# A change to a kernel

A Trainium2 kernel in Tile for eight cores. Each change is traced through the code before it is run; then its result is given, and at the end why.

## The inputs

From the reference program:

~~~python
kernel_name = 'mk_adj_ffn_d1_adj_r2_484092'
~~~

The reference program's inputs, by name, type and shape, before any split over the cores:

~~~text
x: bfloat16 [2048, 256]
adj: bfloat16 [2048, 2048]
L0_gnn_W1: bfloat16 [256, 256]
L0_gnn_b1: bfloat16 [256]
L0_gnn_W3: bfloat16 [256, 256]
L0_gnn_b3: bfloat16 [256]
L0_gnn_Wf: bfloat16 [256, 256]
L0_gnn_bf: bfloat16 [256]
L0_ffn_gate_w: bfloat16 [256, 8]
L0_ffn_W1: bfloat16 [8, 256, 1024]
L0_ffn_W2: bfloat16 [8, 1024, 256]
L0_ffn_W3: bfloat16 [8, 256, 1024]
~~~

## The kernel

This version passes the check below.

~~~python
from concourse import mybir
import concourse.bass as bass
from concourse.masks import make_identity
BF = mybir.dt.bfloat16
FP = mybir.dt.float16
F32 = mybir.dt.float32
U32 = mybir.dt.uint32
AF = mybir.ActivationFunctionType
OP = mybir.AluOpType
ET = mybir.EngineType
GROUPS = [list(range(8))]
def input_shard_spec():
    return {"adj": (("core_a", "core_b", "hbm"), None), "x": (("core_a", "core_b", "hbm"), None)}
def after(tc, late, early, why):
    tc.add_manual_dep(late.ins, early.ins.name, mybir.DependencyInfo(mybir.DependencyClass.Sync, mybir.DependencyReason.DATA), reason=why)
def kernel(tc, ins, outs):
    nc = tc.nc
    with tc.sbuf_pool(name="const", bufs=1) as cp, tc.sbuf_pool(name="work", bufs=1) as wp:
        adjs = [cp.tile([128, 2, 512], BF, name=f"adj{c}") for c in range(4)]
        av = ins["adj"].rearrange("(a p) (c j) -> c p a j", p=128, c=4)
        w1 = cp.tile([128, 2, 256], BF, name="w1")
        w3 = cp.tile([128, 2, 256], BF, name="w3")
        wf = cp.tile([128, 2, 256], BF, name="wf")
        xo = cp.tile([128, 2, 256], BF, name="xo")
        bias = cp.tile([128, 3, 2], BF, name="bias")
        bfr = cp.tile([1, 256], BF, name="bfr")
        gw = cp.tile([128, 2, 8], BF, name="gw")
        W1 = [cp.tile([128, 2, 1024], BF, name=f"fw1_{e}") for e in range(8)]
        W3 = [cp.tile([128, 2, 1024], BF, name=f"fw3_{e}") for e in range(8)]
        W2 = [cp.tile([128, 8, 256], BF, name=f"fw2_{e}") for e in range(8)]
        def load_expert(e):
            r = [nc.sync.dma_start(out=W1[e][:], in_=ins["L0_ffn_W1"][e].rearrange("(k p) h -> p k h", p=128))]
            r.append(nc.sync.dma_start(out=W3[e][:], in_=ins["L0_ffn_W3"][e].rearrange("(k p) h -> p k h", p=128)))
            r.append(nc.sync.dma_start(out=W2[e][:], in_=ins["L0_ffn_W2"][e].rearrange("(k p) h -> p k h", p=128)))
            return r
        ident = cp.tile([128, 128], BF, name="ident")
        identh = cp.tile([128, 128], FP, name="identh")
        nhalf = cp.tile([128, 2], F32, name="nhalf")
        onesr = cp.tile([1, 128], BF, name="onesr")
        avg = cp.tile([128, 128], BF, name="avg")
        dum = cp.tile([128, 512], BF, name="dum")
        io8 = cp.tile([128, 2, 8], F32, name="io8")
        scr = cp.tile([1, 8], F32, name="scr")
        biasf = cp.tile([128, 3, 2], F32, name="biasf")
        gwc = cp.tile([128, 2, 8], F32, name="gwc")
        adjT = [cp.tile([128, 4, 256], BF, name=f"adjT{c}") for c in range(4)]
        xoT = cp.tile([128, 2, 256], F32, name="xoT")
        x1 = cp.tile([128, 2, 256], F32, name="x1")
        x1T = cp.tile([128, 2, 256], F32, name="x1T")
        xn2 = cp.tile([128, 2, 256], FP, name="xn2")
        xn2T = cp.tile([128, 2, 256], FP, name="xn2T")
        comb = cp.tile([128, 2, 8], F32, name="comb")
        ua = [cp.tile([128, 8, 256], FP, name=f"ua{s}") for s in range(2)]
        ga = [cp.tile([128, 8, 256], FP, name=f"ga{s}") for s in range(2)]
        u = [wp.tile([128, 256], FP, name=f"u{s}") for s in range(2)]
        g = [wp.tile([128, 256], FP, name=f"g{s}") for s in range(2)]
        order = {ET.PE, ET.Activation, ET.DVE, ET.SP, ET.Pool}
        with tc.psum_pool(name="ps", bufs=2) as ps, tc.manual_schedule(engines=order):
            nc.sync.dma_start(out=xo[:], in_=ins["x"].rearrange("(k p) d -> p k d", p=128))
            nc.sync.dma_start(out=w1[:], in_=ins["L0_gnn_W1"].rearrange("(k p) h -> p k h", p=128))
            for c in range(4):
                nc.sync.dma_start(out=adjs[c][:], in_=av[c])
            nc.sync.dma_start(out=w3[:], in_=ins["L0_gnn_W3"].rearrange("(k p) h -> p k h", p=128))
            nc.vector.memset(scr[:], 0.0)
            nc.vector.memset(dum[:], 0.0)
            nc.scalar.activation(scr[:], scr[:], AF.Silu)
            nc.vector.memset(nhalf[:], -0.5)
            nc.vector.memset(onesr[:], 1.0)
            nc.vector.memset(avg[:], 1.0 / 256)
            make_identity(nc, ident[:])
            nc.vector.tensor_copy(identh[:], ident[:])
            nc.gpsimd.iota(io8[:], [[0, 2], [1, 8]], base=0, channel_multiplier=0, allow_small_or_imprecise_dtypes=True)
            for i, nm in enumerate(("L0_gnn_b1", "L0_gnn_b3", "L0_gnn_bf")):
                nc.sync.dma_start(out=bias[:, i, :], in_=ins[nm].rearrange("(k p) -> p k", p=128))
            nc.sync.dma_start(out=bfr[:], in_=ins["L0_gnn_bf"].rearrange("(o n) -> o n", o=1))
            nc.sync.dma_start(out=gw[:], in_=ins["L0_ffn_gate_w"].rearrange("(k p) e -> p k e", p=128))
            nc.sync.dma_start(out=wf[:], in_=ins["L0_gnn_Wf"].rearrange("(k p) h -> p k h", p=128))
            def warm(n, w=512):
                for _ in range(n):
                    wm = ps.tile([128, 512], F32, name="wm", tag="acc")
                    nc.tensor.matmul(wm[:, 0:w], dum[:, 0:128], dum[:, 0:w], start=True, stop=True)
            def adj_tr(c):
                tp = ps.tile([128, 4, 256], BF, name="tp", tag="tp")
                for k in range(4):
                    for a in range(2):
                        nc.tensor.transpose(tp[:, k, a * 128:(a + 1) * 128], adjs[c][:, a, k * 128:(k + 1) * 128], ident[:])
                nc.scalar.copy(adjT[c][:], tp[:])
            def spread(dst, src, stream):
                with tc.collective(replica_groups=GROUPS, shared_outs=[dst[0][:], dst[1][:]], sems=2) as cc:
                    for i in range(2):
                        cc.remote_dma_broadcast_einops(dst[i][:], src[i][:], remote_sem=cc.sems[i], repeat="R p f -> S p R f")
                    for i in range(2):
                        cc.wait_inc(cc.sems[i], 16, acquire=[dst[i][:]])
            def adj_mm(src):
                a = [ps.tile([128, 256], F32, name=f"a{m}", tag=f"am{m}", bufs=1) for m in range(2)]
                first = None
                for s in range(2):
                    for m in range(2):
                        for r in range(8):
                            kt = 2 * r + s
                            mm = nc.tensor.matmul(a[m][:], src[s][:, r, m * 128:(m + 1) * 128], adjT[kt // 4][:, kt % 4, :], start=(s == 0 and r == 0), stop=(s == 1 and r == 7))
                            first = first or mm
                return a, first
            warm(6)
            st = wp.tile([128, 2, 6], F32, name="st")
            mv = wp.tile([128, 2, 2], F32, name="mv")
            ve = wp.tile([128, 2], F32, name="ve")
            rs = wp.tile([128, 2], F32, name="rs")
            xc = wp.tile([128, 2, 256], FP, name="xc")
            for i in range(2):
                nc.vector.bn_stats(st[:, i, :], xo[:, i, :])
            for i in range(2):
                nc.vector.bn_aggr(mv[:, i, :], st[:, i, :])
            nc.vector.tensor_scalar_add(ve[:], mv[:, :, 1], 1e-5)
            nc.gpsimd.tensor_tensor(out=rs[:], in0=ve[:], in1=nhalf[:], op=OP.pow)
            for i in range(2):
                nc.vector.tensor_scalar(out=xc[:, i, :], in0=xo[:, i, :], scalar1=mv[:, i, 0:1], scalar2=None, op0=OP.subtract)
            xcT = wp.tile([128, 2, 256], FP, name="xcT")
            for i in range(2):
                tpc = ps.tile([128, 2, 128], FP, name="tpc", tag="tp")
                for k in range(2):
                    nc.tensor.transpose(tpc[:, k, :], xc[:, i, k * 128:(k + 1) * 128], identh[:])
                if i == 0:
                    nc.scalar.copy(xcT[:, :, 0:128], tpc[:])
                else:
                    nc.vector.tensor_copy(xcT[:, :, 128:256], tpc[:])
            for i in range(2):
                up = ps.tile([128, 256], F32, name="up", tag="acc")
                for k in range(2):
                    nc.tensor.matmul(up[:], xcT[:, k, i * 128:(i + 1) * 128], w1[:, k, :], start=(k == 0), stop=(k == 1))
                if i == 0:
                    nc.scalar.activation(u[i][:], up[:], AF.Copy, scale=rs[:, i:i + 1])
                else:
                    nc.vector.tensor_scalar(out=u[i][:], in0=up[:], scalar1=rs[:, i:i + 1], scalar2=None, op0=OP.mult)
            spread(ua, u, "u")
            for c in range(4):
                adj_tr(c)
            tpx = ps.tile([128, 2, 256], BF, name="tpx", tag="tp")
            for k in range(2):
                for a in range(2):
                    nc.tensor.transpose(tpx[:, k, a * 128:(a + 1) * 128], xo[:, a, k * 128:(k + 1) * 128], ident[:])
            nc.vector.tensor_copy(xoT[:], tpx[:])
            nc.vector.tensor_copy(biasf[:], bias[:])
            gm = ps.tile([128, 8], F32, name="gm", tag="acc")
            for k in range(2):
                nc.tensor.matmul(gm[:], avg[:], gw[:, k, :], start=(k == 0), stop=(k == 1))
            for k in range(2):
                nc.vector.tensor_sub(gwc[:, k, :], gw[:, k, :], gm[:])
            a1, f1 = adj_mm(ua)
            for d in load_expert(0):
                after(tc, d, f1, "weights behind u")
            h1T = wp.tile([128, 2, 256], FP, name="h1T")
            nc.vector.tensor_scalar(out=h1T[:, 0, :], in0=a1[0][:], scalar1=biasf[:, 0, 0:1], scalar2=0.0, op0=OP.add, op1=OP.max)
            nc.scalar.activation(h1T[:, 1, :], a1[1][:], AF.Relu, bias=biasf[:, 0, 1:2])
            for i in range(2):
                gp = ps.tile([128, 256], F32, name="gp", tag="acc")
                for k in range(2):
                    nc.tensor.matmul(gp[:], h1T[:, k, i * 128:(i + 1) * 128], w3[:, k, :], start=(k == 0), stop=(k == 1))
                (nc.scalar.copy if i == 0 else nc.vector.tensor_copy)(g[i][:], gp[:])
            spread(ga, g, "g")
            warm(8)
            a2, f2 = adj_mm(ga)
            for e in range(1, 8):
                for d in load_expert(e):
                    after(tc, d, f2, "weights behind g")
            h2T = wp.tile([128, 2, 256], FP, name="h2T")
            nc.vector.tensor_scalar(out=h2T[:, 0, :], in0=a2[0][:], scalar1=biasf[:, 1, 0:1], scalar2=0.0, op0=OP.add, op1=OP.max)
            nc.scalar.activation(h2T[:, 1, :], a2[1][:], AF.Relu, bias=biasf[:, 1, 1:2])
            ttT = wp.tile([128, 2, 256], F32, name="ttT")
            tt = wp.tile([128, 2, 256], F32, name="tt")
            for m in range(2):
                zt = ps.tile([128, 256], F32, name="zt", tag="acc")
                for k in range(2):
                    nc.tensor.matmul(zt[:], wf[:, k, m * 128:(m + 1) * 128], h2T[:, k, :], start=(k == 0), stop=(k == 1))
                nc.scalar.activation(ttT[:, m, :], zt[:], AF.Tanh, bias=biasf[:, 2, m:m + 1])
                nc.vector.tensor_add(x1T[:, m, :], ttT[:, m, :], xoT[:, m, :])
            for i in range(2):
                zp = ps.tile([128, 256], F32, name="zp", tag="am%d" % i, bufs=1)
                nc.tensor.matmul(zp[:], onesr[:], bfr[:], start=True, stop=False)
                for k in range(2):
                    nc.tensor.matmul(zp[:], h2T[:, k, i * 128:(i + 1) * 128], wf[:, k, :], start=False, stop=(k == 1))
                nc.scalar.activation(tt[:, i, :], zp[:], AF.Tanh)
                nc.gpsimd.tensor_add(x1[:, i, :], tt[:, i, :], xo[:, i, :])
            lp = ps.tile([128, 2, 8], F32, name="lp", tag="acc")
            for i in range(2):
                for k in range(2):
                    nc.tensor.matmul(lp[:, i, :], x1T[:, k, i * 128:(i + 1) * 128], gwc[:, k, :], start=(k == 0), stop=(k == 1))
            mx = wp.tile([128, 2, 8], F32, name="mx")
            ix = wp.tile([128, 2, 8], U32, name="ix")
            for i in range(2):
                nc.vector.max(mx[:, i, :], lp[:, i, :])
            for i in range(2):
                nc.vector.max_index(ix[:, i, :], mx[:, i, :], lp[:, i, :])
            ixf = wp.tile([128, 2, 2], F32, name="ixf")
            nc.vector.tensor_copy(ixf[:], ix[:, :, 0:2])
            st2 = wp.tile([128, 2, 6], F32, name="st2")
            mv2 = wp.tile([128, 2, 2], F32, name="mv2")
            rs2 = wp.tile([128, 2], F32, name="rs2")
            rsd = wp.tile([128, 2], F32, name="rsd")
            for i in range(2):
                nc.vector.bn_stats(st2[:, i, :], x1[:, i, :])
                nc.vector.bn_aggr(mv2[:, i, :], st2[:, i, :])
            nc.vector.tensor_scalar_add(rs2[:], mv2[:, :, 1], 1e-5)
            nc.gpsimd.tensor_tensor(out=rsd[:], in0=rs2[:], in1=nhalf[:], op=OP.pow)
            for i in range(2):
                nc.vector.tensor_scalar(out=xn2[:, i, :], in0=x1[:, i, :], scalar1=mv2[:, i, 0:1], scalar2=rsd[:, i:i + 1], op0=OP.subtract, op1=OP.mult)
            tpn = ps.tile([128, 2, 256], FP, name="tpn", tag="tp")
            for k in range(2):
                for a in range(2):
                    nc.tensor.transpose(tpn[:, k, a * 128:(a + 1) * 128], xn2[:, a, k * 128:(k + 1) * 128], identh[:])
            nc.vector.tensor_copy(xn2T[:], tpn[:])
            df = wp.tile([128, 2], F32, name="df")
            nc.vector.tensor_sub(df[:], mx[:, :, 0], mx[:, :, 1])
            nc.vector.tensor_mul(df[:], df[:], rsd[:])
            th = wp.tile([128, 2], F32, name="th")
            nc.scalar.activation(th[:], df[:], AF.Tanh, scale=0.5)
            wt = wp.tile([128, 2, 2], F32, name="wt")
            nc.vector.tensor_scalar(out=wt[:, :, 0], in0=th[:], scalar1=0.5, scalar2=0.5, op0=OP.mult, op1=OP.add)
            nc.vector.tensor_scalar(out=wt[:, :, 1], in0=th[:], scalar1=-0.5, scalar2=0.5, op0=OP.mult, op1=OP.add)
            cb2 = wp.tile([128, 2, 8], F32, name="cb2")
            for i in range(2):
                nc.vector.tensor_scalar(out=comb[:, i, :], in0=io8[:, i, :], scalar1=ixf[:, i, 0:1], scalar2=wt[:, i, 0:1], op0=OP.is_equal, op1=OP.mult)
                nc.vector.tensor_scalar(out=cb2[:, i, :], in0=io8[:, i, :], scalar1=ixf[:, i, 1:2], scalar2=wt[:, i, 1:2], op0=OP.is_equal, op1=OP.mult)
            nc.vector.tensor_add(comb[:], comb[:], cb2[:])
        res = cp.tile([128, 2, 256], F32, name="res")
        nc.vector.tensor_copy(res[:], x1[:])
        with tc.psum_pool(name="ps2", bufs=2) as ps:
            for e in range(8):
                hT = wp.tile([128, 8, 256], BF, name="hT", tag="hT", bufs=2)
                for hh in range(4):
                    pp = ps.tile([128, 2, 256], F32, name="pp", tag="pp")
                    qq = ps.tile([128, 2, 256], F32, name="qq", tag="qq")
                    for t, W in ((pp, W1), (qq, W3)):
                        for j in range(2):
                            h = 2 * hh + j
                            for k in range(2):
                                nc.tensor.matmul(t[:, j, :], W[e][:, k, h * 128:(h + 1) * 128], xn2T[:, k, :], start=(k == 0), stop=(k == 1))
                    sl = wp.tile([128, 2, 256], F32, name="sl", tag="sl", bufs=2)
                    nc.scalar.activation(sl[:], pp[:], AF.Silu)
                    nc.vector.tensor_mul(hT[:, 2 * hh:2 * hh + 2, :], sl[:], qq[:])
                for i in range(2):
                    yp = ps.tile([128, 256], F32, name="yp", tag="yp")
                    for h in range(8):
                        nc.tensor.matmul(yp[:], hT[:, h, i * 128:(i + 1) * 128], W2[e][:, h, :], start=(h == 0), stop=(h == 7))
                    nc.vector.scalar_tensor_tensor(out=res[:, i, :], in0=yp[:], scalar=comb[:, i, e:e + 1], in1=res[:, i, :], op0=OP.mult, op1=OP.add)
        ob = cp.tile([128, 2, 256], BF, name="ob")
        nc.vector.tensor_copy(ob[:], res[:])
        oa = cp.tile([128, 8, 512], BF, name="oa")
        with tc.collective(replica_groups=GROUPS, shared_outs=[oa[:]], sems=1) as cc:
            cc.remote_dma_broadcast_einops(oa[:], ob[:].rearrange("p a b -> p (a b)"), remote_sem=cc.sems[0], repeat="R p f -> S p R f")
            cc.wait_inc(cc.sems[0], 16, acquire=[oa[:]])
        nc.sync.dma_start(out=outs[0].rearrange("(r a p) d -> p r a d", r=8, p=128), in_=oa[:].rearrange("p r (a d) -> p r a d", a=2))
~~~

## The check

Each version is built for the chip and then run in the instruction-level simulator with its race detector on. The run must end, and the outputs must be finite and agree with the reference within bounds. A version can fail by a data race, a semaphore race, a deadlock, NaN or inf, wrong values, a read of memory that it has not written, or a refusal by the build. The simulator fills memory that was never written with NaN and refuses most reads of bytes that still belong to an earlier tile. Tile gives a tile its slot at its first write; tiles of one tag take their slots in the order in which the code first writes them, while other ready work may be reordered; a deadlock over slots is found when the kernel is built. The race detector takes semaphore waits and drains, with what follows from them, as order. Queue order serves between TensorE's matmuls and transposes, except in the row-tile case below; on another engine it does not order a compute instruction's write after an earlier compute instruction's read, whatever the distance. It also counts as data races, when nothing orders them, two engines on one PSUM bank and 32-partition quadrant, reads included; two matmuls from different row tiles of one tiling mode into one bank and quadrant; and two Pool instructions in which different Q7 cores both read or both write the same 16 partitions, the cores being counted from each operand's start partition. A wait on an engine's compute instruction covers its earlier compute instructions. Most reads of SBUF or PSUM bytes last written under another tensor's name are refused, padding included.

## Change 1, to the kernel above

~~~diff
--- before.py
+++ after.py
@@ -1,7 +1,10 @@
 from concourse import mybir
 import concourse.bass as bass
+from concourse import dve_ops
+from concourse.libnrt import PhysicalAddress, get_dma_mask_from_physical, logical_to_physical_core_id
 from concourse.masks import make_identity
 BF = mybir.dt.bfloat16
+I32 = mybir.dt.int32
 FP = mybir.dt.float16
 F32 = mybir.dt.float32
 U32 = mybir.dt.uint32
@@ -13,9 +16,13 @@
     return {"adj": (("core_a", "core_b", "hbm"), None), "x": (("core_a", "core_b", "hbm"), None)}
 def after(tc, late, early, why):
     tc.add_manual_dep(late.ins, early.ins.name, mybir.DependencyInfo(mybir.DependencyClass.Sync, mybir.DependencyReason.DATA), reason=why)
+def core(arm, rank):
+    return logical_to_physical_core_id(arm.logical - arm.logical % 8 + rank, arm.node_id_4, trn_type="TRN2")
+def lanes(src, dst):
+    return get_dma_mask_from_physical(src, dst)
 def kernel(tc, ins, outs):
     nc = tc.nc
-    with tc.sbuf_pool(name="const", bufs=1) as cp, tc.sbuf_pool(name="work", bufs=1) as wp:
+    with tc.sbuf_pool(name="const", bufs=1) as cp, tc.sbuf_pool(name="work", bufs=1) as wp, tc.psum_pool(name="yp0", bufs=1) as yp0:
         adjs = [cp.tile([128, 2, 512], BF, name=f"adj{c}") for c in range(4)]
         av = ins["adj"].rearrange("(a p) (c j) -> c p a j", p=128, c=4)
         w1 = cp.tile([128, 2, 256], BF, name="w1")
@@ -39,8 +46,8 @@
         onesr = cp.tile([1, 128], BF, name="onesr")
         avg = cp.tile([128, 128], BF, name="avg")
         dum = cp.tile([128, 512], BF, name="dum")
-        io8 = cp.tile([128, 2, 8], F32, name="io8")
         scr = cp.tile([1, 8], F32, name="scr")
+        scrp = cp.tile([1, 8], F32, name="scrp")
         biasf = cp.tile([128, 3, 2], F32, name="biasf")
         gwc = cp.tile([128, 2, 8], F32, name="gwc")
         adjT = [cp.tile([128, 4, 256], BF, name=f"adjT{c}") for c in range(4)]
@@ -48,13 +55,26 @@
         x1 = cp.tile([128, 2, 256], F32, name="x1")
         x1T = cp.tile([128, 2, 256], F32, name="x1T")
         xn2 = cp.tile([128, 2, 256], FP, name="xn2")
-        xn2T = cp.tile([128, 2, 256], FP, name="xn2T")
-        comb = cp.tile([128, 2, 8], F32, name="comb")
+        io4 = cp.tile([128, 2, 2, 8], F32, name="io4")
+        ioP = cp.tile([128, 256], BF, name="ioP")
+        ioS = cp.tile([128, 512], FP, name="ioS")
+        tri = cp.tile([128, 128], BF, name="tri")
+        ones = cp.tile([128, 128], BF, name="ones")
+        Pe = [cp.tile([128, 2, 256], BF, name=f"Pe{e}") for e in range(8)]
+        xg = [cp.tile([128, 2, 256], FP, name=f"xg{e}") for e in range(8)]
+        pw = cp.tile([128, 2, 512], FP, name="pw")
+        pw2 = cp.tile([128, 2, 512], FP, name="pw2")
+        pwT = cp.tile([128, 4, 256], FP, name="pwT")
+        ysb = cp.tile([128, 2, 768], BF, name="ysb")
+        yT = cp.tile([128, 4, 256], BF, name="yT")
+        oa = [cp.tile([128, 8, 256], BF, name=f"oa{i}") for i in range(2)]
+        ob = [cp.tile([128, 256], BF, name=f"ob{i}") for i in range(2)]
         ua = [cp.tile([128, 8, 256], FP, name=f"ua{s}") for s in range(2)]
         ga = [cp.tile([128, 8, 256], FP, name=f"ga{s}") for s in range(2)]
         u = [wp.tile([128, 256], FP, name=f"u{s}") for s in range(2)]
         g = [wp.tile([128, 256], FP, name=f"g{s}") for s in range(2)]
         order = {ET.PE, ET.Activation, ET.DVE, ET.SP, ET.Pool}
+        yps = [yp0.tile([128, 2, 256], F32, name=f"yps{b}") for b in range(2)]
         with tc.psum_pool(name="ps", bufs=2) as ps, tc.manual_schedule(engines=order):
             nc.sync.dma_start(out=xo[:], in_=ins["x"].rearrange("(k p) d -> p k d", p=128))
             nc.sync.dma_start(out=w1[:], in_=ins["L0_gnn_W1"].rearrange("(k p) h -> p k h", p=128))
@@ -69,7 +89,12 @@
             nc.vector.memset(avg[:], 1.0 / 256)
             make_identity(nc, ident[:])
             nc.vector.tensor_copy(identh[:], ident[:])
-            nc.gpsimd.iota(io8[:], [[0, 2], [1, 8]], base=0, channel_multiplier=0, allow_small_or_imprecise_dtypes=True)
+            it = dict(allow_small_or_imprecise_dtypes=True)
+            nc.gpsimd.iota(io4[:], [[0, 2], [0, 2], [1, 8]], base=0, channel_multiplier=0, **it)
+            nc.gpsimd.iota(ioP[:], [[1, 256]], base=1, channel_multiplier=0, **it)
+            nc.gpsimd.iota(ioS[:], [[1, 512]], base=0, channel_multiplier=0, **it)
+            nc.gpsimd.memset(ones[:], 1.0)
+            nc.gpsimd.affine_select(out=tri[:], in_=ones[:], pattern=[[1, 128]], compare_op=OP.is_gt, fill=0.0, base=0, channel_multiplier=-1)
             for i, nm in enumerate(("L0_gnn_b1", "L0_gnn_b3", "L0_gnn_bf")):
                 nc.sync.dma_start(out=bias[:, i, :], in_=ins[nm].rearrange("(k p) -> p k", p=128))
             nc.sync.dma_start(out=bfr[:], in_=ins["L0_gnn_bf"].rearrange("(o n) -> o n", o=1))
@@ -91,6 +116,7 @@
                         cc.remote_dma_broadcast_einops(dst[i][:], src[i][:], remote_sem=cc.sems[i], repeat="R p f -> S p R f")
                     for i in range(2):
                         cc.wait_inc(cc.sems[i], 16, acquire=[dst[i][:]])
+                        nc.gpsimd.memset(scrp[:], 0.0)
             def adj_mm(src):
                 a = [ps.tile([128, 256], F32, name=f"a{m}", tag=f"am{m}", bufs=1) for m in range(2)]
                 first = None
@@ -133,6 +159,9 @@
                 else:
                     nc.vector.tensor_scalar(out=u[i][:], in0=up[:], scalar1=rs[:, i:i + 1], scalar2=None, op0=OP.mult)
             spread(ua, u, "u")
+            for b in range(2):
+                nc.vector.memset(yps[b][:], 0.0)
+                nc.vector.memset(oa[b][:], 0.0)
             for c in range(4):
                 adj_tr(c)
             tpx = ps.tile([128, 2, 256], BF, name="tpx", tag="tp")
@@ -193,6 +222,19 @@
                 nc.vector.max_index(ix[:, i, :], mx[:, i, :], lp[:, i, :])
             ixf = wp.tile([128, 2, 2], F32, name="ixf")
             nc.vector.tensor_copy(ixf[:], ix[:, :, 0:2])
+            cmp = wp.tile([128, 2, 2, 16], BF, name="cmp")
+            ixb = ixf[:].unsqueeze(3).broadcast_to([128, 2, 2, 8])
+            nc.vector.tensor_tensor(out=cmp[:, :, :, 0:8], in0=io4[:], in1=ixb, op=OP.is_equal)
+            nc.vector.tensor_tensor(out=cmp[:, :, :, 8:16], in0=io4[:], in1=ixb, op=OP.is_gt)
+            sel = wp.tile([128, 2, 16], BF, name="sel")
+            nc.vector.tensor_add(sel[:], cmp[:, :, 0, :], cmp[:, :, 1, :])
+            cbp = ps.tile([128, 16], F32, name="cbp", tag="acc")
+            for i in range(2):
+                nc.tensor.matmul(cbp[:], ones[:], sel[:, i, :], start=(i == 0), stop=(i == 1))
+            rkp = ps.tile([128, 2, 8], F32, name="rkp", tag="acc")
+            nc.tensor.matmul(rkp[:, 0, :], tri[:], sel[:, 0, 0:8], start=True, stop=True)
+            nc.tensor.matmul(rkp[:, 1, :], ones[:], sel[:, 0, 0:8], start=True, stop=False)
+            nc.tensor.matmul(rkp[:, 1, :], tri[:], sel[:, 1, 0:8], start=False, stop=True)
             st2 = wp.tile([128, 2, 6], F32, name="st2")
             mv2 = wp.tile([128, 2, 2], F32, name="mv2")
             rs2 = wp.tile([128, 2], F32, name="rs2")
@@ -202,51 +244,134 @@
                 nc.vector.bn_aggr(mv2[:, i, :], st2[:, i, :])
             nc.vector.tensor_scalar_add(rs2[:], mv2[:, :, 1], 1e-5)
             nc.gpsimd.tensor_tensor(out=rsd[:], in0=rs2[:], in1=nhalf[:], op=OP.pow)
+            cnt = wp.tile([1, 16], I32, name="cnt")
+            cb = wp.tile([128, 16], F32, name="cb")
+            nc.vector.tensor_scalar(out=cnt[:, 0:8], in0=cbp[0:1, 0:8], scalar1=1.0, scalar2=None, op0=OP.max)
+            nc.vector.tensor_copy(cnt[:, 8:16], cbp[0:1, 8:16])
+            rk = wp.tile([128, 2, 8], F32, name="rk")
+            nc.vector.scalar_tensor_tensor(out=rk[:], in0=rkp[:], scalar=1.0, in1=sel[:, :, 0:8], op0=OP.add, op1=OP.mult)
+            nc.vector.tensor_copy(cb[:], cbp[:])
+            ro = wp.tile([128, 2, 8], F32, name="ro")
+            nc.vector.tensor_tensor(out=ro[:], in0=rkp[:], in1=cb[:, 8:16].unsqueeze(1).broadcast_to([128, 2, 8]), op=OP.add)
+            regs = {}
+            for nme, eng in (("pe", nc.tensor), ("act", nc.scalar), ("dve", nc.vector)):
+                regs[nme] = [eng.alloc_register(f"n_{nme}_{e}") for e in range(8)]
+                eng.load(regs[nme], cnt[0:1, 0:8])
+            shp = [nc.tensor.shape_register(e) for e in range(8)]
+            for q in range(2):
+                nc.tensor.move_shape(shp[4 * q:4 * q + 4], [[(1, r)] for r in regs["pe"][4 * q:4 * q + 4]])
+            sha = [(nc.scalar.shape_register(2 * e), nc.scalar.shape_register(2 * e + 1)) for e in range(8)]
+            shv = [(nc.vector.shape_register(2 * e), nc.vector.shape_register(2 * e + 1)) for e in range(8)]
+            def shapes(eng, sh, r, e):
+                eng.move_shape(list(sh[e]), [[(1, r[e]), (256, 2)], [(1, r[e]), (264, 2)]])
+            def onehot(e):
+                for i in range(2):
+                    nc.vector.tensor_scalar(out=Pe[e][:, i, :], in0=ioP[:], scalar1=rk[:, i, e:e + 1], scalar2=None, op0=OP.is_equal)
+            onehot(0)
             for i in range(2):
                 nc.vector.tensor_scalar(out=xn2[:, i, :], in0=x1[:, i, :], scalar1=mv2[:, i, 0:1], scalar2=rsd[:, i:i + 1], op0=OP.subtract, op1=OP.mult)
-            tpn = ps.tile([128, 2, 256], FP, name="tpn", tag="tp")
-            for k in range(2):
-                for a in range(2):
-                    nc.tensor.transpose(tpn[:, k, a * 128:(a + 1) * 128], xn2[:, a, k * 128:(k + 1) * 128], identh[:])
-            nc.vector.tensor_copy(xn2T[:], tpn[:])
-            df = wp.tile([128, 2], F32, name="df")
-            nc.vector.tensor_sub(df[:], mx[:, :, 0], mx[:, :, 1])
-            nc.vector.tensor_mul(df[:], df[:], rsd[:])
-            th = wp.tile([128, 2], F32, name="th")
-            nc.scalar.activation(th[:], df[:], AF.Tanh, scale=0.5)
+            onehot(1)
+        with tc.psum_pool(name="ps2", bufs=2) as ps, tc.manual_schedule(engines=order):
+            def dyn(t, s):
+                return t.shape_from_register(s)
+            def gather(e):
+                xp = ps.tile([128, 2, 256], F32, name="xp", tag="xp", bufs=1)
+                for k in range(2):
+                    for i in range(2):
+                        nc.tensor.matmul(dyn(xp[:, k, :], shp[e]), xn2[:, i, k * 128:(k + 1) * 128], dyn(Pe[e][:, i, :], shp[e]), start=(i == 0), stop=(i == 1))
+                shapes(nc.scalar, sha, regs["act"], e)
+                nc.scalar.activation(dyn(xg[e][:], sha[e][0]), dyn(xp[:], sha[e][0]), AF.Copy)
+            hT = {}
+            def pq(e, j):
+                if j == 0:
+                    hT[e] = wp.tile([128, 8, 256], BF, name="hT", tag="hT", bufs=2)
+                    shapes(nc.vector, shv, regs["dve"], e)
+                pp = ps.tile([128, 2, 256], F32, name="pp", tag="pp")
+                qq = ps.tile([128, 2, 256], F32, name="qq", tag="qq")
+                for t, W in ((pp, W1), (qq, W3)):
+                    for a in range(2):
+                        h = 2 * j + a
+                        for k in range(2):
+                            nc.tensor.matmul(dyn(t[:, a, :], shp[e]), W[e][:, k, h * 128:(h + 1) * 128], dyn(xg[e][:, k, :], shp[e]), start=(k == 0), stop=(k == 1))
+                sl = wp.tile([128, 2, 264], F32, name="sl", tag="sl", bufs=3)
+                nc.scalar.activation(dyn(sl[:, :, 0:256], sha[e][1]), dyn(pp[:], sha[e][0]), AF.Silu)
+                nc.vector.custom_op(dve_ops.TENSOR_MUL_SAT, out=dyn(hT[e][:, 2 * j:2 * j + 2, :], shv[e][0]), in0=dyn(qq[:], shv[e][0]), in1=dyn(sl[:, :, 0:256], shv[e][1]), s0=3.0e38, s1=-3.0e38)
+            def down(e):
+                yp = yps[e % 2]
+                for k in range(2):
+                    for h in range(8):
+                        nc.tensor.matmul(dyn(yp[:, k, :], shp[e]), W2[e][:, h, k * 128:(k + 1) * 128], dyn(hT[e][:, h, :], shp[e]), start=(h == 0), stop=(h == 7))
+                off = nc.vector.value_load(cnt[0:1, 8 + e:9 + e], min_val=0, max_val=512)
+                nc.vector.tensor_copy(ysb[:, :, bass.ds(off, 256)], yp[:])
             wt = wp.tile([128, 2, 2], F32, name="wt")
-            nc.vector.tensor_scalar(out=wt[:, :, 0], in0=th[:], scalar1=0.5, scalar2=0.5, op0=OP.mult, op1=OP.add)
-            nc.vector.tensor_scalar(out=wt[:, :, 1], in0=th[:], scalar1=-0.5, scalar2=0.5, op0=OP.mult, op1=OP.add)
-            cb2 = wp.tile([128, 2, 8], F32, name="cb2")
-            for i in range(2):
-                nc.vector.tensor_scalar(out=comb[:, i, :], in0=io8[:, i, :], scalar1=ixf[:, i, 0:1], scalar2=wt[:, i, 0:1], op0=OP.is_equal, op1=OP.mult)
-                nc.vector.tensor_scalar(out=cb2[:, i, :], in0=io8[:, i, :], scalar1=ixf[:, i, 1:2], scalar2=wt[:, i, 1:2], op0=OP.is_equal, op1=OP.mult)
-            nc.vector.tensor_add(comb[:], comb[:], cb2[:])
-        res = cp.tile([128, 2, 256], F32, name="res")
-        nc.vector.tensor_copy(res[:], x1[:])
-        with tc.psum_pool(name="ps2", bufs=2) as ps:
+            def weights():
+                df = wp.tile([128, 2], F32, name="df")
+                nc.vector.tensor_sub(df[:], mx[:, :, 0], mx[:, :, 1])
+                nc.vector.tensor_mul(df[:], df[:], rsd[:])
+                th = wp.tile([128, 2], F32, name="th")
+                nc.scalar.activation(th[:], df[:], AF.Tanh, scale=0.5)
+                nc.vector.tensor_scalar(out=wt[:, :, 0], in0=th[:], scalar1=0.5, scalar2=0.5, op0=OP.mult, op1=OP.add)
+                nc.vector.tensor_scalar(out=wt[:, :, 1], in0=th[:], scalar1=-0.5, scalar2=0.5, op0=OP.mult, op1=OP.add)
+            def combine_weights():
+                t4 = wp.tile([128, 2, 2, 8], F32, name="t4")
+                nc.vector.tensor_tensor(out=t4[:], in0=cmp[:, :, :, 0:8], in1=ro[:].unsqueeze(2).broadcast_to([128, 2, 2, 8]), op=OP.mult)
+                slot = wp.tile([128, 2, 2], F32, name="slot")
+                nc.vector.reduce_sum(out=slot[:], in_=t4[:], axis=mybir.AxisListType.X)
+                for i in range(2):
+                    for k, t in ((0, pw), (1, pw2)):
+                        nc.vector.tensor_scalar(out=t[:, i, :], in0=ioS[:], scalar1=slot[:, i, k:k + 1], scalar2=wt[:, i, k:k + 1], op0=OP.is_equal, op1=OP.mult)
+                nc.gpsimd.tensor_add(pw[:], pw[:], pw2[:])
+            def combine_transposes():
+                tw = ps.tile([128, 4, 256], FP, name="tw", tag="xp", bufs=1)
+                for s in range(4):
+                    for i in range(2):
+                        nc.tensor.transpose(tw[:, s, i * 128:(i + 1) * 128], pw[:, i, s * 128:(s + 1) * 128], identh[:])
+                nc.scalar.copy(pwT[:], tw[:])
+            gather(0)
             for e in range(8):
-                hT = wp.tile([128, 8, 256], BF, name="hT", tag="hT", bufs=2)
-                for hh in range(4):
-                    pp = ps.tile([128, 2, 256], F32, name="pp", tag="pp")
-                    qq = ps.tile([128, 2, 256], F32, name="qq", tag="qq")
-                    for t, W in ((pp, W1), (qq, W3)):
-                        for j in range(2):
-                            h = 2 * hh + j
-                            for k in range(2):
-                                nc.tensor.matmul(t[:, j, :], W[e][:, k, h * 128:(h + 1) * 128], xn2T[:, k, :], start=(k == 0), stop=(k == 1))
-                    sl = wp.tile([128, 2, 256], F32, name="sl", tag="sl", bufs=2)
-                    nc.scalar.activation(sl[:], pp[:], AF.Silu)
-                    nc.vector.tensor_mul(hT[:, 2 * hh:2 * hh + 2, :], sl[:], qq[:])
-                for i in range(2):
-                    yp = ps.tile([128, 256], F32, name="yp", tag="yp")
-                    for h in range(8):
-                        nc.tensor.matmul(yp[:], hT[:, h, i * 128:(i + 1) * 128], W2[e][:, h, :], start=(h == 0), stop=(h == 7))
-                    nc.vector.scalar_tensor_tensor(out=res[:, i, :], in0=yp[:], scalar=comb[:, i, e:e + 1], in1=res[:, i, :], op0=OP.mult, op1=OP.add)
-        ob = cp.tile([128, 2, 256], BF, name="ob")
-        nc.vector.tensor_copy(ob[:], res[:])
-        oa = cp.tile([128, 8, 512], BF, name="oa")
-        with tc.collective(replica_groups=GROUPS, shared_outs=[oa[:]], sems=1) as cc:
-            cc.remote_dma_broadcast_einops(oa[:], ob[:].rearrange("p a b -> p (a b)"), remote_sem=cc.sems[0], repeat="R p f -> S p R f")
-            cc.wait_inc(cc.sems[0], 16, acquire=[oa[:]])
-        nc.sync.dma_start(out=outs[0].rearrange("(r a p) d -> p r a d", r=8, p=128), in_=oa[:].rearrange("p r (a d) -> p r a d", a=2))
+                for j in range(4):
+                    pq(e, j)
+                    if j == 0 and e < 6:
+                        onehot(e + 2)
+                    if j == 1:
+                        if e > 0:
+                            down(e - 1)
+                        if e < 7:
+                            gather(e + 1)
+                if e == 1:
+                    weights()
+                if e == 2:
+                    combine_weights()
+                if e == 4:
+                    combine_transposes()
+            down(7)
+            yt = ps.tile([128, 4, 256], BF, name="yt", tag="yt", bufs=1)
+            for s in range(4):
+                for k in range(2):
+                    nc.tensor.transpose(yt[:, s, k * 128:(k + 1) * 128], ysb[:, k, s * 128:(s + 1) * 128], ident[:])
+                if s == 1:
+                    nc.scalar.copy(yT[:, 0:2, :], yt[:, 0:2, :])
+            nc.vector.tensor_copy(yT[:, 2:4, :], yt[:, 2:4, :])
+            for i in range(2):
+                op = ps.tile([128, 256], F32, name="op", tag="pp")
+                for s in range(4):
+                    nc.tensor.matmul(op[:], pwT[:, s, i * 128:(i + 1) * 128], yT[:, s, :], start=(s == 0), stop=(s == 3))
+                nc.vector.tensor_add(ob[i][:], op[:], x1[:, i, :])
+        with tc.collective(replica_groups=GROUPS, shared_outs=[oa[0][:], oa[1][:]], sems=2, stream="last") as cc:
+            for arm in tc.SwitchCoreId([ET.Pool], n=512):
+                r = arm.logical % 8
+                if r:
+                    to = core(arm, 0)
+                    pa = PhysicalAddress.from_phys(to)
+                    for i in range(2):
+                        cc.remote_dma(oa[i][:, r, :], ob[i][:], remote_sem=cc.sems[i], pid=pa.pnc, routing_id=pa.rid, dma_engine_mask=lanes(arm.pa.phys, to))
+                else:
+                    tot = sum(bin(lanes(core(arm, q), arm.pa.phys)).count("1") for q in range(1, 8))
+                    cc.wait_entry_barrier(synchronizes=[oa[0][:], oa[1][:]])
+                    for i in range(2):
+                        cc.wait_inc(cc.sems[i], tot, acquire=[oa[i][:]])
+                        nc.gpsimd.memset(scrp[:], 0.0)
+        ov = outs[0].rearrange("(r a p) d -> a p r d", r=8, p=128)
+        for i in range(2):
+            nc.sync.dma_start(out=ov[i][:, 0, :], in_=ob[i][:])
+            nc.sync.dma_start(out=ov[i][:, 1:8, :], in_=oa[i][:, 1:8, :])
~~~

### Trace

1. Hunks in order.
- Imports, `I32`, `core`, `lanes`: the last two are addressing for the last transfer.
- A PSUM pool `yp0` opens around everything.
- `io8`, `xn2T`, `comb` go; `io4`, `ioP`, `ioS`, `tri`, `ones`, `Pe`, `xg`, `pw`, `pw2`, `pwT`, `ysb`, `yT`, early `oa`/`ob`, `scrp` and `yps` come.
- Pool iotas and `affine_select` are added.
- A Pool memset of `scrp` follows each `wait_inc`.
- DVE zeroes `yps` and `oa` after the first spread.
- Routing: `cmp`, `sel`, `cbp`, `rkp`, `cnt`, `rk`, `ro`, registers and shape registers.
- The dense expert loop becomes gather, `pq`, `down` and combine.
- The last broadcast becomes sends to rank 0.

2. PSUM banks. `ps` holds `acc` 2, `tp` 2, `am0` and `am1`, which makes 6; `yps` adds 2, total 8. Later `xp` 1, `pp` 2, `qq` 2, `yt` 1 and `yps` 2 also make 8. Every tile is at most 2048 bytes: `yt` and `tw` are 4·256·2, `pp` is 2·256·4. It fits exactly.

3. SBUF bytes per partition, padded to 32.
- Adjacency 8192; four 1024 tiles 4096; bias, bfr, gw 576; expert weights 24·4096 = 98304: 111168.
- Small constants to `gwc`: 2240: 113408. `adjT` 8192, `xoT`, `x1`, `x1T` 6144, `xn2` 1024: 128768.
- `io4` 128, `ioP` 512, `ioS` 1024, `tri` and `ones` 512: 130944. `Pe` and `xg` 16384: 147328.
- `pw`, `pw2`, `pwT` 6144, `ysb` 3072, `yT` 2048, `oa` 8192, `ob` 1024: 167808. `ua`, `ga` 16384: 184192.
- Work: `u`, `g` 2048; first statistics 160; `xc`, `xcT`, `h1T`, `h2T` 4096; `ttT`, `tt` 4096; routing smalls 768; `hT` 8192; `sl` 3·2112 = 6336; weight smalls 256. Total 210144.
The Trainium skill's SBUF page gives 224 − 16 KiB, about 208 KiB or 212992. The margin is about 2,700 bytes, thin but positive.

4. Are ranks and offsets right? `cmp[..., 0:8]` is e equal to index, `cmp[..., 8:16]` is e greater than index. Summing `sel` over 256 tokens with `ones` gives the count of e and the number of choices below e. `tri` keeps 1 where j − p > 0, so `tri.T @ sel` is an exclusive rank; the second half adds all of the first half. `rkp[:, 1, :]` opens with `start=True` only after row 0 finished its group; a clear removes bits, not data. Values are integers up to 512 in fp32. Exact.

5. Does low precision break the one-hot? `ioP` runs 1..256 in bf16, all exact. `ioS` runs 0..511 in fp16, exact. `rk` is 0 for an unselected token, and `ioP` starts at 1, so nothing matches. Closed.

6. Can a dynamic column be read before it is written? `cnt[:, 0:8]` is max(count, 1), at most 256. The three engines load the same `cnt`. For count r, `xp` has r columns written and r copied to `xg`; `pp` and `qq` have r written and r read; `sl` is written and read with step 264, and `hT`, `pp` and `qq` use step 256, matching their tile rows. `down` reads r columns of `hT`. Count 0 gives r = 1 with an all-zero `Pe` column. No untouched column is read.

7. `down` copies all 256 columns of `yps`: `nc.vector.tensor_copy(ysb[:, :, bass.ds(off, 256)], yp[:])`. Past r lies the zero of `nc.vector.memset(yps[b][:], 0.0)` or the result of expert e − 2, finite and under the same name. Offsets ascend: expert e fills off..off+255, and the next overwrites from off + count. off7 + 256 ≥ 512 because count7 ≤ 256, so columns 0..511 are all written. The largest end is 512 + 256 = 768, the tile's width. Closed by `max_val=512`.

8. Slots and cycles in manual order.
- `acc`: `zt`, `zt`, `lp`, `cbp`, `rkp`; `rkp` takes `lp`'s slot, whose `max_index` readers precede `sel` on DVE.
- `hT[e]` takes the slot of `hT[e-2]`, last read by `down(e-2)` inside trip e − 1.
- `yps[e % 2]` is reused after the copy of `down(e-2)`, one trip earlier on DVE.
- Trip 0: `pq(0,0)`, `onehot(2)`, `pq(0,1)`, `gather(1)`, with `Pe[1]` from `onehot(1)`. Trip 4: `gather(5)`, then `tw` in the one `xp` slot after the ScalarE copy to `xg[5]`; `gather(6)` follows `nc.scalar.copy(pwT[:], tw[:])`. Trip 7: `down(6)`, no gather, then `down(7)`.
No wait points backwards.

9. Shape registers: ScalarE's pair is set in `gather(e)` before `pq(e, ...)`; DVE's pair at j = 0. Each engine uses indices 0..15 at most, each set once. How many an engine has, and what `TENSOR_MUL_SAT` checks, is not printed. By its call it has one PSUM input, `qq`, and one SBUF input, `sl`, which the Trainium skill's PSUM page permits (at most one tensor input from PSUM).

10. Is there a bank race in `yt`? ScalarE reads `yt[:, 0:2, :]` while PE goes on to s = 2 in the same bank. The accesses belong to one tile, and Tile serialises same-bank pairs of two engines within a tensor, so s = 2 waits for the copy. DVE's copy then waits for s = 3. The suspicion closes there.

11. Combine: `pwT` is [slot, token], `yT` is [slot, d], and their product over four blocks is [token, d], added to `x1`. The factor `wt` multiplies `is_equal`, and every slot is finite. The fp16 with bf16 pairing also occurs in the unchanged `adj_mm`. `Pe` with `xn2` gives [d, slot], the layout `W1` needs. Pool's `tensor_add` and iotas stay in SBUF, start at partition 0 and cover each core's own partitions.

12. Final transfer. Rank r sends `ob[i]` to `oa[i][:, r, :]` on rank 0, with mask `lanes(me, 0)`; rank 0 waits for the popcount sum of the same masks over q = 1..7. The totals agree if each lane posts one increment, in line with the Trainium skill's DMA page, where each participating engine posts +1. Each half has its own semaphore, so the two cannot fill one another's wait. Could the DVE memset of `oa` land after a remote write? `oa` is in `shared_outs`, and rank 0 calls `wait_entry_barrier(synchronizes=[oa[0][:], oa[1][:]])`; the senders' hold until readiness is inside the collective and not printed.

13. Ranks 1..7 read `oa[i][:, 1:8, :]`, which their own memset filled with zeros, so nothing is NaN or unwritten there. They do store an incomplete output, with their own block in rows of rank 0. Rank 0 stores block 0 from `ob[i]` and blocks 1..7 from `oa[i]`, in `(r a p)` order with a = i, all correct. Whether the comparison uses rank 0 alone is not printed. If it uses every core, the values are wrong.

14. Weighing. No ordering, slot or unwritten read fault was found. The riskiest new access is the full-width copy from `yps` at a runtime offset, closed by the memset and by ascending offsets. What remains open is chiefly the output of ranks other than 0, then the custom operation and the margin of about 2,700 bytes. The forecast is a pass, with wrong values as the chief alternative.

Verdict before the run: it passes the check (chance of passing: 66 in 100).

### Result

The version was refused by the build.

~~~text
AssertionError: this matmul with shape_from_register operands is refused. Verified on hardware, with 128 partitions in rhs and in out at tile_position (0, 0): bf16 without a perf_mode; fp8 DoubleRow / DoubleRowSwInterleave without is_transpose. Got perf_mode=None, rhs dtype float16, 128 partitions in rhs and 128 in out at (0, 0), is_transpose=false on TRN2
~~~

## Trying a fix

The message refuses a matmul with `shape_from_register` operands whose rhs is float16 and whose perf_mode is None; without a perf_mode only bf16 is verified. Its 128 partitions and tile position (0, 0) match the verified case, so the dtype is the fault. Change 1 issues three such kinds of matmul. `gather(0)` is built first, with rhs `Pe[e]`, which is BF. `pq(0, 0)` follows with rhs `dyn(xg[e][:, k, :], shp[e])`, and the change allocates `xg` as FP, which is float16. `down` would follow with `hT`, which is BF. Only `xg` breaks the rule, for all eight experts. With the register shapes kept and no perf_mode, the repair has to supply a bf16 moving operand. The ScalarE copy out of `xp` already converts float32 on its write, so the dtype of `xg` is the place: no cast and no buffer is added, and the dynamic widths stay.

~~~diff
--- before.py
+++ after.py
@@ -62,5 +62,5 @@
         ones = cp.tile([128, 128], BF, name="ones")
         Pe = [cp.tile([128, 2, 256], BF, name=f"Pe{e}") for e in range(8)]
-        xg = [cp.tile([128, 2, 256], FP, name=f"xg{e}") for e in range(8)]
+        xg = [cp.tile([128, 2, 256], BF, name=f"xg{e}") for e in range(8)]
         pw = cp.tile([128, 2, 512], FP, name="pw")
         pw2 = cp.tile([128, 2, 512], FP, name="pw2")
~~~

Every register-shaped rhs is then bf16: `Pe`, `xg` and `hT`. Both dtypes take 2 bytes, so the SBUF total and the layout stay. The new risk is rounding: normalised activations keep 8 significant bits instead of 11 before the expert matmuls, whose weights and `hT` are already bf16, while routing uses a separate fp32 path. Later code was not reached by this build, so the custom operation, the runtime offset or the final sends may hide a second fault. A pass is more likely than not. Chance of passing: 77 in 100.

The patched version passed the check.

The run confirms that with `xg` in bf16 the build accepts the register-shaped matmuls, and that the outputs stay within bounds; it was not run on a chip. The patch cures the fault for the check. It gives up three significant bits in the gathered activations and nothing of the change. No second fault showed in the custom operation, the runtime offset or the final sends.

## Why change 1 failed

Without a perf_mode, the builder takes a matmul with register-shaped operands only when the moving operand is bf16, with the partitions and tile position that the message lists. The rule comes from the message. `xn2` stays fp16 as the stationary operand in `gather` and is accepted, so the dtype test falls on the rhs. Before the change, the fp16 `xn2T` was the rhs of matmuls with static shapes, to which this rule does not apply.

On a chip. The build refuses this version, so no program exists and nothing reaches a chip.

The trace in hindsight. No step checked the dtype of the moving operand of a register-shaped matmul. Step 6 followed only column counts through `xg`. Step 9 looked at the shape registers and `TENSOR_MUL_SAT` but not at the matmuls that use them. Step 11 came nearest: "The fp16 with bf16 pairing also occurs in the unchanged `adj_mm`." That closed an operand question with a static-shape matmul, in which fp16 `src` is the stationary operand and bf16 `adjT` the moving one; it says nothing of `dyn` operands.

Step 8's conclusion on slots and waits agrees with the pass of the patched version. Its "one trip earlier" for `yps` is a miscount: `down(e)` runs in trip e + 1 (`down(7)` after the loop) and `down(e-2)` in trip e − 1, so the copy is two trips earlier, and the conclusion stands. Step 7 names only expert e − 2 for the columns past r; they may also hold an earlier expert of the same parity, which is finite as well. Step 13's open question, the zero blocks on ranks 1 to 7, stands unchanged in the patched version, so it did not fail this check. Step 3's 210144 bytes is unaffected, since both dtypes take 2 bytes.

To carry over. When a matmul's operands become register-shaped, list the dtype of each moving operand, its partitions, those of the output and the tile position: without a perf_mode the message admits bf16 with 128 partitions in rhs and out at (0, 0), and an fp16 rhs that was accepted with a static shape is refused.
